# A change to a kernel

A Trainium2 kernel in raw Bass. Each change is traced through the code before it is run; then its result is given, and at the end why.

## The inputs

The reference program's inputs, by name, type and shape:

~~~text
L0_attn_x: float32 [4, 1024, 256]
L0_attn_q_w: float32 [256, 256]
L0_attn_k_w: float32 [256, 256]
L0_attn_v_w: float32 [256, 256]
L0_attn_q_b: float32 [256]
L0_attn_k_b: float32 [256]
L0_attn_v_b: float32 [256]
L0_attn_out_w: float32 [256, 256]
L0_attn_out_b: float32 [256]
L0_ffn_ln1_w: float32 [256]
L0_ffn_ln2_w: float32 [256]
L0_ffn_Wq: float32 [256, 256]
L0_ffn_Wk: float32 [256, 256]
L0_ffn_Wv: float32 [256, 256]
L0_ffn_Wo: float32 [256, 256]
L0_ffn_A: float32 [256, 16]
L0_ffn_B: float32 [16, 1024]
L0_ffn_W_in_base: float32 [1024, 256]
L0_ffn_W_up_base: float32 [1024, 256]
L0_ffn_W_down: float32 [256, 1024]
~~~

## The kernel

This version passes the check below. Parts that the changes do not touch are left out, as marked.

~~~python
from collections import namedtuple
from contextlib import ExitStack
import numpy as np
import concourse.bass as bass
from concourse import mybir
F32 = mybir.dt.float32
BF16 = mybir.dt.bfloat16
F32R = mybir.dt.float32r
ALU = mybir.AluOpType
ACT = mybir.ActivationFunctionType
AX = mybir.AxisListType
P = 128
B, S, D = 4, 1024, 256
H, HD = 16, 16
# ... lines 15 to 19 left out
CT = CH // P
HALVES = S // CH
GH = 4
GROUPS = B * H // GH
GD = GH * HD
NG = H // GH
ST = S // P
VW = 32
PARTS = 3
HALF = P // 2
# ... lines 30 to 35 left out
SLOTS = 2 * STACKS
# ... lines 37 to 50 left out
    def sb(self, name, shape, dt=F32, ctx=None):
        return (ctx or self.ctx).enter_context(self.nc.sbuf_tensor(name, shape, dt))
    def ps(self, name, shape, ctx, dt=F32):
        return ctx.enter_context(self.nc.psum_tensor(name, shape, dt))
    def sem(self, name):
        return self.ctx.enter_context(self.nc.semaphore(name))
def build(nc, a, out):
    with ExitStack() as ctx:
        p = Program(nc, ctx, a, out)
        p.q_scr = [nc.dram_tensor(f"q_scr{n}", (2, B * D, S), F32, kind="Internal").ap() for n in range(2)]
        p.k_scr = [nc.dram_tensor(f"k_scr{n}", (2, B * D, S), F32, kind="Internal").ap() for n in range(2)]
        p.v_scr = [nc.dram_tensor(f"v_scr{n}", (B * HALVES, P, CT * H * VW), F32, kind="Internal").ap() for n in range(2)]
        p.att_scr = [nc.dram_tensor(f"att_scr{n}", (GROUPS, S, GD), F32, kind="Internal").ap() for n in range(2)]
        p.u_scr = nc.dram_tensor("u_scr", (B * S, D), F32, kind="Internal").ap()
        p.zT_scr = nc.dram_tensor("zT_scr", (D, B * S), F32, kind="Internal").ap()
# ... lines 66 to 72 stand in the diff
        p.ks = [p.sb("k0", K_SHAPE, F32R)]
        p.va = [p.sb(f"v{s}", [P, ST, GH, VW]) for s in range(VSETS)]
# ... lines 75 to 83 stand in the diff
        with nc.Block() as block:
            with ExitStack() as early:
                p.ident_bf = p.sb("ident_bf", [P, P], BF16, early)
# ... lines 87 to 99 left out
def constants(p, block):
# ... lines 101 to 103 left out
    def load_x(sp, n):
        lo, hi = x_rows[n]
        sp.dma_start(p.x_all[:, lo // P:hi // P, :], p.a["x"][lo:hi, :].rearrange("(t p) c -> p t c", p=P)).then_inc(p.x_in[n], 16)
    p.load_x = load_x
    p.constants_set, p.ident_made, p.rows_clear = p.sem("constants_set"), p.sem("ident_made"), p.sem("rows_clear")
# ... lines 109 to 115 left out
    def _(pool):
        nc.gpsimd.memset(p.eps[:, 0:1], LN_EPS).then_inc(p.constants_set, 1)
        nc.gpsimd.memset(p.eps[:, 1:2], RMS_EPS).then_inc(p.constants_set, 1)
# ... lines 119 to 125 stand in the diff
                                    pattern=[[-1, P]], channel_multiplier=1).then_inc(made, 1)
        for form, step in ((0, -1), (1, 1)):
            nc.gpsimd.affine_select(out=p.causal[:, form, :], in_=p.causal[:, form, :], compare_op=ALU.is_ge, fill=MASKED, base=0,
                                    pattern=[[step, P]], channel_multiplier=-step).then_inc(shaped, 1)
        clear_rows(p, p.qs[0], p.ks[0], p.rows_clear)
    def place_constants(sp):
        sp.wait_ge(p.rows_clear, 2)
        set_ones(p, sp, p.ks[0], p.ones_in)
        sp.wait_ge(shaped, 3)
        for j in range(2):
            for half in range(2):
                to, of = slice(j * HALF, (j + 1) * HALF), slice(half * HALF, (half + 1) * HALF)
                sp.dma_start(p.pick[to, half, :], p.ident_bf[of, :]).then_inc(p.masks_in, 16)
                for form in range(2):
                    sp.dma_start(p.masks[form][to, half, :], p.causal[of, form, :]).then_inc(p.masks_in, 16)
    p.place_constants = place_constants
def clear_rows(p, q, k, done):
    p.nc.gpsimd.memset(q[:].bitcast(F32).rearrange("p c h t -> p (c h t)"), 0.0).then_inc(done, 1)
    p.nc.gpsimd.memset(k[:].bitcast(F32).rearrange("p h t -> p (h t)"), 0.0).then_inc(done, 1)
def set_ones(p, eng, k, done):
# ... lines 146 to 152 stand in the diff
def rows_in(w):
    return w.rearrange("(k p) n -> p k n", p=P)
def load_qk(p, sp, layer, g, q, k):
    for j in range(len(Q_HALVES)):
        load_part(p, sp, layer, g, q, k, j)
def load_part(p, sp, layer, g, q, k, j):
    s, of = g % SLOTS, min(g, GROUPS - 1)
    base, rows = s % 2 * HALF, slice(of * GD, (of + 1) * GD)
    to = slice(base + j * HD, base + (j + 1) * HD)
    for c in range(HALVES):
        sp.dma_start(q[to, c, :, :].bitcast(F32), p.q_scr[layer][Q_HALVES[j], rows, c * CH:(c + 1) * CH].rearrange("(h d) t -> d h t", d=HD)).then_inc(p.qk_in[layer][s], 16)
    sp.dma_start(k[to, :, :].bitcast(F32), p.k_scr[layer][K_HALVES[j], rows, :].rearrange("(h d) t -> d h t", d=HD)).then_inc(p.qk_in[layer][s], 16)
# ... lines 165 to 170 left out
def load_v(p, sp, layer, g):
    s, (b, hg) = g % VSETS, divmod(g, NG)
    for h in range(HALVES):
        sp.dma_start(p.va[s][:, h * CT:(h + 1) * CT, :, :].rearrange("p t h c -> p t (h c)"),
                     p.v_scr[layer][b * HALVES + h].rearrange("p (t n) -> p t n", t=CT)[:, :, hg * GH * VW:(hg + 1) * GH * VW]).then_inc(p.v_in[layer][s], 16)
def store_v(sp, scr, b, h, vout, stored):
    sp.dma_start(scr[bass.ds(b * HALVES + h, 1), :, :].rearrange("o p n -> p (o n)"), vout[:].rearrange("p t h c -> p (t h c)")).then_inc(stored, 16)
def project_rope(p, block):
    nc, a = p.nc, p.a
    with ExitStack() as ctx:
        def sb(name, shape, dt=F32):
            return p.sb("r_" + name, shape, dt, ctx)
        def sem(name):
            return p.sem("r_" + name)
        NAMES = ("v", "q", "qr", "k", "kr")
        w = sb("w", [P, len(NAMES), KC, D])
        w_half = [sb(f"w_{n}", [P, len(NAMES), KC, D], F32R) for n in ("hi", "lo")]
# ... lines 188 to 196 left out
        xnT = [[sb(f"xnT_{n}{h}", [P, KC, CH], F32R) for n in ("hi", "lo")] for h in range(2)]
# ... lines 198 to 260 left out
        def _(pool):
# ... lines 262 to 270 left out
            for j in range(len(NAMES)):
                pool.wait_ge(hi_made, j + 1)
                nc.gpsimd.tensor_tensor(w_half[1][:, j, :, :], w[:, j, :, :], w_half[0][:, j, :, :].bitcast(F32), ALU.subtract).then_inc(lo_made, 1)
# ... lines 274 to 276 left out
        def _(act):
# ... lines 278 to 291 left out
            def round_turned(b, h):
                act.wait_ge(t_done, chunk(b, h) + 1 + AHEAD)
                nc.scalar.copy(xnT[h][0][:], t_ps[:]).then_inc(hi_done, 1)
            def first_part(b, h, u):
# ... lines 296 to 298 left out
                nc.scalar.copy(parts[u][:, 0, :], t_sum[k][:]).then_inc(part_done[0], 1)
# ... lines 300 to 308 left out
            act.wait_ge(p.constants_set, 6)
# ... lines 310 to 313 left out
            for j in range(len(NAMES)):
                nc.scalar.copy(w_half[0][:, j, :, :], w[:, j, :, :]).then_inc(hi_made, 1)
# ... lines 316 to 319 left out
        def _(dve):
# ... lines 321 to 327 left out
            def invert(b, h):
                n = chunk(b, h)
                dve.wait_ge(sd_done, n + 1)
                nc.vector.reciprocal(rstd[h][:], sd[h][:]).then_inc(rstd_done, 1)
                dve.wait_ge(rstd_done, 2 * n + 1)
                nc.vector.scalar_tensor_tensor(shift[h][:], mv[h][:, :, 0], -1.0, rstd[h][:], ALU.mult, ALU.mult).then_inc(rstd_done, 1)
            def rest_turned(b, h):
                dve.wait_ge(hi_done, chunk(b, h) + 1)
                nc.vector.tensor_tensor(xnT[h][1][:], t_ps[:], xnT[h][0][:].bitcast(F32), ALU.subtract).then_inc(lo_done, 1)
            def turn_by_angle(b, h, u):
# ... lines 338 to 341 left out
                nc.vector.scalar_tensor_tensor(t_cos[k][:], pair_ps[k][:, 0, :], bias[:, j, m:m + 1], cos[:, cols],
                                               ALU.add, ALU.mult).then_inc(cos_done, 1)
                nc.vector.scalar_tensor_tensor(t_sin[k][:], pair_ps[k][:, 1, :], bias[:, j + 1, m:m + 1], sin[:, cols],
                                               ALU.add, ALU.mult).then_inc(sin_done, 1)
            def take_rest(b, h, u):
                k, n = u % 2, unit(b, h, u)
                dve.wait_ge(part_done[0], n + 1)
                nc.vector.tensor_tensor(parts[u][:, 1, :], t_sum[k][:], parts[u][:, 0, :].bitcast(F32), ALU.subtract).then_inc(part_done[1], 1)
# ... lines 350 to 389 left out
        def _(pe):
            def turn(b, h):
# ... lines 392 to 439 left out
def attention(p, block, layer, causal, before, behind):
    nc = p.nc
    va, att_scr, qk_in, v_in = p.va, p.att_scr[layer], p.qk_in[layer], p.v_in[layer]
    with ExitStack() as ctx:
        def sb(name, shape, dt=F32):
            return p.sb(f"a{layer}_" + name, shape, dt, ctx)
        def sem(name):
# ... lines 447 to 453 stand in the diff
        rest_max = sb("rest_max", [P, GH, CT]) if causal else None
        s_ps = [p.ps(f"a{layer}_s{j}", [P, CH], ctx) for j in range(3)]
        o_ps = p.ps(f"a{layer}_o_ps", [P, CH], ctx)
# ... lines 457 to 465 stand in the diff
        def pair_of(g):
            s = g % SLOTS
            return qs[s // 2], ks[s // 2], s % 2 * HALF
        last_copy = pair_of(GROUPS)
# ... lines 470 to 478 left out
        def pieces_of(g, kt, c):
            lo = first_q(kt, c)
            out = []
            if causal and c * CH + lo == kt * P:
                out.append((kt, 0, GH, lo, lo + P))
                lo += P
            if lo < CH:
                n = heads_a_bank(CH - lo)
                rest = [(kt, h, n, lo, CH) for h in range(0, GH, n)]
                out += [rest[h] for h in (0, 2, 1, 3)] if on_both(g, n) else rest
            return out
        def units_of(c):
            out = []
            for qt in range(c * CT, (c + 1) * CT):
                width = (qt + 1) * P if causal else S
                for lo in range(0, width, SLOT * CH):
                    hi = min(lo + SLOT * CH, width)
                    n = 1 if hi - lo > CH else min(GH, SLOT * heads_a_bank(hi - lo))
                    out += [(qt, h, n, lo, hi) for h in range(0, GH, n)]
            return out
        def ring_of(g, c):
            done_before = (g, 0) if c else (g - 1, 1)
            turned = (g + 1, 0) if c else (g, 1)
            units = units_of(c) if g + 1 < GROUPS else []
            tiles = key_tiles(c)
            columns = [GH * (CH - first_q(kt, c)) for kt in tiles]
            area = [n * (hi - lo) for qt, h, n, lo, hi in units]
            out, done, u = [], 0, 0
            for i, kt in enumerate(tiles):
                here = []
                done += columns[i]
                while u < len(units) and sum(area[:u + 1]) <= done:
                    here.append(("max", *units[u]))
                    u += 1
                if i == 0 and g >= 0 and turned[0] < GROUPS:
                    here.insert(1, ("turn", *turned))
                if i == 1 and done_before[0] >= 0:
                    here.append(("out", *done_before))
                if g == GROUPS - 1:
                    here += [("front", n) for n, at in enumerate(behind.FRONT) if at == (c, i)]
                out.append(here)
            assert u == len(units)
            return out
# ... lines 522 to 541 stand in the diff
        def bank_of(number):
            first = slot(number) * SLOT
            return ring[first // 2][:, first % 2:first % 2 + SLOT, :]
        piece_number, step_number, step_end = {}, {}, {}
        for g, c in halves:
            for kt in key_tiles(c):
                step_number[g, c, kt] = len(step_number)
# ... lines 549 to 568 stand in the diff
            before.buffers(sp)
            sp.wait_ge(rows_clear, 2)
            set_ones(p, sp, ks[1], ones_in)
            load_qk(p, sp, layer, 2, qs[1], ks[1])
            for g in range(GROUPS):
                place_max(g, 1)
                if g == 0:
                    load_qk(p, sp, layer, 3, qs[1], ks[1])
# ... lines 577 to 586 left out
                if g == NG + 1:
                    for c in range(HALVES):
                        sp.wait_ge(stored[c], 16 * NG)
                    behind.load_first(sp)
            store(GROUPS - 1, 1)
            for c in range(HALVES):
                sp.wait_ge(stored[c], 16 * GROUPS)
# ... lines 594 to 620 stand in the diff
                        number = front_number[behind.FRONT_ACT]
                        act.wait_ge(ring_full, number + 1)
                        behind.act_in_front(act, bank_of(number))
        @block.vector
        def _(dve):
            def maximum(g, number, qt, h, heads, lo, hi):
# ... lines 627 to 629 left out
                dve.wait_ge(ring_full, number + 1)
# ... lines 631 to 634 left out
                elif heads * width == CH:
                    scores = ps[:, 0, :].rearrange("p (n w) -> p n w", w=width)
                else:
                    scores = ps[:, :, 0:width]
# ... lines 639 to 681 stand in the diff
                for here in ring_of(g, c):
                    for entry in here:
                        take(g + 1, (g, c), entry)
        @block.tensor
        def _(pe):
            def mask(ps, base, form, opens):
                for half in (form, 1 - form):
                    cols = slice(half * HALF, P) if form == 0 else slice(0, (half + 1) * HALF)
                    rows, first = slice(base, base + HALF), half == form
# ... lines 691 to 694 left out
            def score(g, number, qt, h, heads, first, end):
# ... lines 696 to 701 left out
                for i in range(heads):
                    for lo in range(first, end, CH):
                        hi = min(end, lo + CH)
                        added = diagonal and not filled and hi == end
                        bank, at = ((lo - first) // CH, 0) if width > CH else (i // in_bank, i % in_bank * width)
                        yield hi - lo
                        if qt == h == i == lo == 0:
                            if g == 2:
                                pe.wait_ge(ones_in, 16 * 2)
# ... lines 711 to 717 stand in the diff
                            mask(ps[:, bank, :].rearrange("p (n w) -> p n w", n=in_bank), base, 0, True)
                        last = nc.tensor.matmul(ps[:, bank, at:at + hi - lo], q[rows, qt // CT, h + i, qt % CT * P:(qt % CT + 1) * P], k[rows, h + i, lo:hi],
# ... lines 720 to 722 left out
                last.then_inc(ring_full, 1)
            def keys_by_queries(g, c, kt):
                for piece in pieces_of(g, kt, c):
                    _, h, heads, lo, hi = piece
                    n, width = piece_number[g, c, piece], hi - lo
                    diagonal = causal and c * CH + lo == kt * P
                    q, k, base = last_copy if on_both(g, heads) and h >= GH // 2 else pair_of(g)
                    rows = slice(base, base + AROWS)
# ... lines 731 to 737 stand in the diff
                            pe.wait_ge(exp_done, n - SB + 1)
                        if diagonal and i == 0:
                            mask(s_ps[n % SB][:].rearrange("p (n w) -> p n w", n=heads), base, 1, True)
                        ps = s_ps[n % SB][:, i * width:(i + 1) * width]
                        last = nc.tensor.matmul(ps, k[rows, h + i, kt * P:(kt + 1) * P], q[rows, c, h + i, lo:hi],
# ... lines 743 to 754 stand in the diff
            def weigh(g, c, kt, queries=None):
                j, (lo, hi) = step_number[g, c, kt], queries or (first_q(kt, c), CH)
                pe.wait_ge(exp_done, step_end[g, c, kt])
                if kt == 0:
                    if g or c:
                        pe.wait_ge(o_copied, HALVES * g + c)
# ... lines 761 to 767 left out
            def ring_work(g, where, entries):
                for entry in entries:
                    number = ring_number[where, entry]
                    kind, *rest = entry
                    if kind == "max":
                        yield from score(g, number, *rest)
                    elif kind == "turn":
# ... lines 775 to 783 stand in the diff
                        yield 0
                        turn_out(*rest, number)
            def begin(products):
                return [products, next(products, None)]
# ... lines 788 to 835 left out
            pe.wait_ge(p.ones_in, 16 * 2)
# ... lines 837 to 851 left out
        last_bank, last_o = ring[0][:, 0, :], o_ps[:]
        def scored(eng):
            eng.wait_ge(s_full, len(piece_number))
        def last_copy_o(act):
            act.wait_ge(pv_done, steps_until(GROUPS - 1, 1))
# ... lines 857 to 863 stand in the diff
        def last_divide(dve):
# ... lines 865 to 876 stand in the diff
        def buffers_free(eng):
            for c in range(HALVES):
                eng.wait_ge(stored[c], 16 * GROUPS)
        return Ended(ring_read, pieces_read, buffers_free, scored, last_copy_o, last_turn, last_divide)
def load_attention(sp, scr, b, h, att, loaded):
    for hg in range(NG):
        sp.dma_start(att[:, :, hg * GD:(hg + 1) * GD],
                     scr[bass.ds(b * NG + hg, 1), h * CH:(h + 1) * CH, :].rearrange("o (t p) c -> p (o t) c", p=P)).then_inc(loaded, 16)
def tile_of(x, n):
    return x[:, bass.ds(n, 1), :].rearrange("p o c -> p (o c)")
class ProjectionInputs:
    def __init__(self, p, lasting):
        def sb(name, shape):
            return p.sb("f_" + name, shape, F32, lasting)
# ... lines 891 to 903 left out
        self.loaded, self.scaled = p.sem("f_w_loaded"), p.sem("f_w_scaled")
    def prepare(self, pool):
        nc, a = self.p.nc, self.p.a
        for n, t in self.w.items():
# ... lines 908 to 913 stand in the diff
            for kc in range(KC):
                t = self.w[name][:, kc, :]
# ... lines 916 to 921 stand in the diff
    def load_first(self, sp):
        for h in range(HALVES):
# ... lines 924 to 926 left out
    def front_products(self, pe, n, ps):
# ... lines 928 to 935 left out
        else:
            rows = ps.rearrange("p k (t c) -> p (k t) c", c=D)
            for t in range(CT):
                for kc in range(KC):
                    yield D
# ... lines 941 to 947 stand in the diff
        else:
# ... lines 949 to 955 stand in the diff
            for t in range(CT):
                nc.vector.bn_aggr(self.mv[0][0][:, t, :], self.stats[0][0][:, t, :]).then_inc(self.mv_done[0], 1)
def project_ffn(p, block, inputs, before):
    nc = p.nc
    with ExitStack() as ctx:
        def sb(name, shape, dt=F32):
            return p.sb("f_" + name, shape, dt, ctx)
        def sem(name):
            return p.sem("f_" + name)
# ... lines 965 to 1056 left out
        def _(act):
# ... lines 1058 to 1071 left out
            def front_copy(b, h):
                act.wait_ge(att_turned, chunk(b, h) + 1 + AHEAD)
                nc.scalar.copy(attT[h][:], attT_ps[:]).then_inc(attT_done, 1)
            def split(b, h, i):
                k, n = i % 2, unit(b, h, i)
                act.wait_ge(parts_free[i], 16 * (chunk(b, h) + 1))
                act.wait_ge(unit_done, n + 1)
                nc.scalar.copy(parts[i][:, 0, :], unit_ps[k][:]).then_inc(part_done[0], 1)
            def step(b, h, norms, front):
                act.wait_ge(zT_free[h], 16 * (b + 1))
                act.wait_ge(z_turned, chunk(b, h) + 1 + AHEAD)
                nc.scalar.copy(zT[h][:], zT_ps[:]).then_inc(zT_done, 1)
# ... lines 1084 to 1108 left out
        def _(dve):
# ... lines 1110 to 1118 left out
            def invert(b, h, j):
                n = chunk(b, h)
                dve.wait_ge(sd_done[j], n + 1)
                nc.vector.reciprocal(rstd[j][h][:], sd[j][h][:]).then_inc(rstd_done[j], 1)
            def take_y(b, h):
# ... lines 1124 to 1126 left out
                nc.vector.tensor_tensor(y[h][:], row_ps[:], obias[:].unsqueeze(1).broadcast_to([P, CT, D]), ALU.add).then_inc(y_done, 1)
                dve.wait_ge(y_done, n + 2)
                moments(b, h, 0, lambda tile, t: y[h][:, t, :], None)
            def norm_y(b, h):
# ... lines 1131 to 1133 left out
                for t in range(CT):
                    nc.vector.tensor_scalar(yn[h][:, t, :], y[h][:, t, :], mv[0][h][:, t, 0:1], rstd[0][h][:, t:t + 1],
                                            ALU.subtract, ALU.mult).then_inc(yn_done, 1)
            def norm_x1(b, h):
# ... lines 1138 to 1140 left out
                nc.vector.tensor_tensor(scaled[h][:], mv[1][h][:, :, 1], rstd[1][h][:], ALU.mult).then_inc(scaled_done, 1)
                dve.wait_ge(scaled_done, n + 1)
                nc.vector.tensor_tensor(square[h][:], scaled[h][:], rstd[1][h][:], ALU.mult).then_inc(square_done, 1)
                dve.wait_ge(u_free[h], 16 * (b + 1))
                for t in range(CT):
                    nc.vector.tensor_scalar(u[h][:, t, :], tile_of(p.x_all, n * CT + t), mv[1][h][:, t, 0:1],
                                            rstd[1][h][:, t:t + 1], ALU.subtract, ALU.mult).then_inc(u_done, 1)
            def take_rest(b, h, i):
                k, n = i % 2, unit(b, h, i)
                dve.wait_ge(part_done[0], n + 1)
                nc.vector.tensor_tensor(parts[i][:, 1, :], unit_ps[k][:], parts[i][:, 0, :].bitcast(F32), ALU.subtract).then_inc(part_done[1], 1)
            def step(b, h, norms, front):
# ... lines 1153 to 1158 left out
                nc.vector.tensor_copy(vout[h][:, :, :, 0:HD], row_ps[:].rearrange("p t (h c) -> p t h c", c=HD)).then_inc(v_copied, 1)
# ... lines 1160 to 1183 left out
        def _(pe):
            def turn(ps, src, done):
# ... lines 1186 to 1188 left out
                last.then_inc(done, 1)
# ... lines 1190 to 1193 left out
            def by_tokens(srcT, weight, done):
# ... lines 1195 to 1198 left out
                last.then_inc(done, 1)
# ... lines 1200 to 1246 left out
class FfnWeights:
    def __init__(self, p, lasting, passing):
        def sb(name, shape, dt=F32, ctx=lasting):
            return p.sb("g_" + name, shape, dt, ctx)
        self.p = p
        shapes = {"gate": [P, KC, F], "up": [P, KC, F], "down": [P, FC, D], "a": [P, KC, P]}
        self.hi = {n: sb(f"hi_{n}", shape, F32R) for n, shape in shapes.items()}
        self.lo = {n: sb(f"lo_{n}", shape, F32R) for n, shape in shapes.items()}
# ... lines 1255 to 1261 left out
        self.whole = sb("whole", [P, KC * F])
# ... lines 1263 to 1274 left out
        self.loaded, self.stepped = p.sem("g_w_loaded"), p.sem("g_w_stepped")
# ... lines 1276 to 1278 left out
    def prepare(self, pool):
        nc, a, whole = self.p.nc, self.p.a, self.whole
        def step(instruction):
            self.steps += 1
            instruction.then_inc(self.stepped, 1)
            pool.wait_ge(self.stepped, self.steps)
# ... lines 1285 to 1299 stand in the diff
        self.split(step, "a", whole[:, 0:KC * P])
# ... lines 1301 to 1313 stand in the diff
    FRONT_ACT = 3
    def front_products(self, pe, n, ps):
        nc = self.p.nc
# ... lines 1317 to 1328 left out
        else:
            for kc in range(KC):
                yield CH
                last = nc.tensor.matmul(ps[:, 0, :], self.woa[:, kc, :], self.attT[:, kc, :], start=kc == 0, stop=kc == KC - 1)
# ... lines 1333 to 1339 stand in the diff
        elif n <= KC:
            self.ready(dve)
# ... lines 1342 to 1348 stand in the diff
        nc.vector.tensor_copy(parts, mod).then_inc(self.modh_first, 1)
        dve.wait_ge(self.modh_first, n + 1)
        nc.vector.tensor_tensor(mod, mod, parts, ALU.subtract).then_inc(self.modh_second, 1)
# ... lines 1352 to 1355 left out
        nc.vector.tensor_tensor(parts[Q3, :], mod[Q3, :], mid[Q3, :], ALU.subtract).then_inc(self.modh_packed, 1)
# ... lines 1357 to 1365 left out
    def split(self, step, name, whole):
        hi, lo = (t[name][:].rearrange("p k n -> p (k n)") for t in (self.hi, self.lo))
        step(self.p.nc.gpsimd.tensor_copy(hi, whole))
        step(self.p.nc.gpsimd.tensor_tensor(lo, whole, hi.bitcast(F32), ALU.subtract))
    def products(self, name):
        hi, lo = self.hi[name], self.lo[name]
        return ((hi, 0), (hi, 1), (lo, 0))
def feed_forward(p, block, w, before):
    nc = p.nc
    with ExitStack() as ctx:
        def sb(name, shape, dt=F32):
            return p.sb("g_" + name, shape, dt, ctx)
        def sem(name):
            return p.sem("g_" + name)
        v_set = [t[:].rearrange("p t h c -> p (t h c)") for t in p.va]
        zT = [[sb(f"zT_{n}{h}", [P, KC, CH], F32R) for n in ("hi", "lo")] for h in range(2)]
# ... lines 1382 to 1439 left out
        def _(pool):
            def z_lo(b, h):
                pool.wait_ge(z_hi_done, chunk(b, h) + 1)
                nc.gpsimd.tensor_tensor(zT[h][1][:], whole_zT[h], zT[h][0][:].bitcast(F32), ALU.subtract).then_inc(z_lo_done, 1)
            def step(this, following):
                b, h = this
                for f in range(FC):
# ... lines 1447 to 1449 left out
                    nc.gpsimd.tensor_tensor(hidden[1][:, f, :], product[f % 2], hidden[0][:, f, :].bitcast(F32), ALU.subtract).then_inc(hidden_done, 1)
# ... lines 1451 to 1459 left out
        def _(act):
            def z_hi(b, h):
                act.wait_ge(chunk_in[h], 16 * C_LOADS * (b + 1))
                nc.scalar.copy(zT[h][0][:], whole_zT[h]).then_inc(z_hi_done, 1)
# ... lines 1464 to 1468 left out
            def round_hidden(b, h, f):
# ... lines 1470 to 1473 left out
                nc.scalar.copy(hidden[0][:, f, :], product[f % 2]).then_inc(hi_done, 1)
            def turned(b, h):
                act.wait_ge(t_done, chunk(b, h) + 1)
                nc.scalar.copy(attT, t_ps[:]).then_inc(attT_done, 1)
# ... lines 1478 to 1499 left out
        def _(dve):
            def modulate(b, h):
                n = chunk(b, h)
                dve.wait_ge(mod_done, n + 1)
                nc.vector.scalar_tensor_tensor(mod, mod, MOD_SCALE, t_ps[:, 1, :], ALU.mult, ALU.mult).then_inc(modh_done, 1)
# ... lines 1505 to 1547 left out
        def _(pe):
            def turn(b, h):
# ... lines 1550 to 1606 left out
def constant_arrays():
# ... lines 1608 to 1614 left out
    turned = np.arange(D) // HD * HD + (np.arange(D) % HD + half) % HD
# ... lines 1616 to 1622 left out
def kernel(**inputs):
# ... lines 1624 to 1631 left out
    cos, sin, turned = constant_arrays()
# ... lines 1633 to 1655 left out
~~~

## The check

Each version is built for the chip and then run in the instruction-level simulator with its race detector on. The run must end, and the outputs must be finite and agree with the reference within bounds. A version can fail by a data race, a semaphore race, a deadlock, NaN or inf, wrong values, a read of memory that it has not written, or a refusal by the build. The simulator fills memory that was never written with NaN and refuses most reads of bytes that still belong to an earlier tile.

## Change 1, to the kernel above

~~~diff
--- before.py
+++ after.py
@@ -66,7 +66,7 @@
         p.ident = p.sb("ident", [P, P])
         p.pick = p.sb("pick", [P, 2, P], BF16)
         p.masks = [p.sb(f"mask{n}", [P, 2, P], BF16) for n in range(2)]
-        p.ones = p.sb("ones", [2, HALF])
+        p.minus = p.sb("minus", [2, HALF])
         p.eps = p.sb("eps", [P, 2])
         p.x_all = p.sb("x_all", [P, B * ST, D])
         p.qs = [p.sb("q0", Q_SHAPE, F32R)]
@@ -75,9 +75,9 @@
         p.qk_in = [[p.sem(f"qk_in{n}_{s}") for s in range(SLOTS)] for n in range(2)]
         p.v_in = [[p.sem(f"v_in{n}_{s}") for s in range(VSETS)] for n in range(2)]
         p.row_max = [p.sb(f"rmax{j}", [P, HALVES, GH, CT]) for j in range(2)]
-        p.neg_max = [p.sb(f"negmax{c}", [GH * CT, 2, P], F32R) for c in range(HALVES)]
+        p.max_parts = [p.sb(f"maxparts{c}", [GH * CT, 2, P], F32R) for c in range(HALVES)]
         p.o_sb = [p.sb(f"o{c}", [P, CH]) for c in range(HALVES)]
-        p.rden = [p.sb(f"rden{c}", [P, CT * GH]) for c in range(HALVES)]
+        p.rden = p.sb("rden", [P, CT * GH])
         p.o_out = [p.sb(f"oout{c}", [P, CT * GH, HD]) for c in range(HALVES)]
         p.ones_in = p.sem("ones_in")
         p.waits_apart = p.sem("waits_apart")
@@ -119,7 +119,7 @@
         nc.gpsimd.memset(p.ident[:], 0.0).then_inc(p.constants_set, 1)
         nc.gpsimd.memset(p.ident_bf[:], 0.0).then_inc(p.constants_set, 1)
         nc.gpsimd.memset(p.causal[:], 0.0).then_inc(p.constants_set, 1)
-        nc.gpsimd.memset(p.ones[:], 1.0).then_inc(p.constants_set, 1)
+        nc.gpsimd.memset(p.minus[:], -1.0).then_inc(p.constants_set, 1)
         pool.wait_ge(p.constants_set, 6)
         for m, made in ((p.ident, p.ident_made), (p.ident_bf, shaped)):
             nc.gpsimd.affine_select(out=m[:], in_=m[:], compare_op=ALU.not_equal, fill=1.0, base=0,
@@ -146,7 +146,7 @@
     for j in range(2):
         rows = slice(j * HALF + SROWS, j * HALF + AROWS)
         eng.dma_start(k[rows, :, :].bitcast(F32).rearrange("o h (r c) -> o (h r) c", c=HALF),
-                      p.ones[:].unsqueeze(1).broadcast_to([2, 2 * GH * ST, HALF])).then_inc(done, 16)
+                      p.minus[:].unsqueeze(1).broadcast_to([2, 2 * GH * ST, HALF])).then_inc(done, 16)
 def wait_apart(p, eng, sem, value):
     eng.wait_ge(sem, value)
     eng.sem_inc(p.waits_apart, 1)
@@ -447,7 +447,7 @@
             return p.sem(f"a{layer}_" + name)
         qs, ks = ([first, sb(n, shape, F32R)] for n, first, shape in (("q", p.qs[0], Q_SHAPE), ("k", p.ks[0], K_SHAPE)))
         probs = [sb(f"p{j}", [P, GH, CH]) for j in range(2)]
-        row_max, neg_max, o_sb, rden, o_out = p.row_max, p.neg_max, p.o_sb, p.rden, p.o_out
+        row_max, max_parts, o_sb, rden, o_out = p.row_max, p.max_parts, p.o_sb, p.rden, p.o_out
         ring = [p.ps(f"a{layer}_ring{j}", [P, 2, CH], ctx) for j in range(2)]
         SLOT = 1 if causal else 2
         RING = 4 // SLOT
@@ -457,9 +457,10 @@
         rows_clear = sem("rows_clear")
         ring_full, ring_free = sem("ring_full"), sem("ring_free")
         rest_done = sem("rest_done") if causal else None
-        neg_hi_done, neg_in = sem("neg_hi_done"), [sem(f"neg_in{c}") for c in range(HALVES)]
+        split_done, placed = sem("split_done"), [sem(f"placed{c}") for c in range(HALVES)]
         s_full, exp_done, pv_done = sem("s_full"), sem("exp_done"), sem("pv_done")
-        o_copied, rden_done, ones_in = sem("o_copied"), sem("rden_done"), sem("ones_in")
+        o_copied, divided, rden_done, ones_in = sem("o_copied"), sem("divided"), sem("rden_done"), sem("ones_in")
+        turned_free = sem("turned_free")
         stored = [sem(f"stored{c}") for c in range(HALVES)]
         LOADS = 3 * len(Q_HALVES)
         SB = len(s_ps)
@@ -522,20 +523,23 @@
         halves = [(g, c) for g in range(GROUPS) for c in range(HALVES)]
         first_ring = [("max", *u) for u in units_of(0)] + [("max", *u) for u in units_of(1)]
         first_ring.insert(len(units_of(0)) + 1, ("turn", 0, 0))
-        ring_number, ring_end, turn_after = {}, {}, {}
-        n_ring = 0
-        for entry in first_ring:
-            ring_number[-1, entry] = n_ring
-            n_ring += 1
-        turn_after[0, 0], turn_after[0, 1] = len(units_of(0)), n_ring
-        for g, c in halves:
-            for here in ring_of(g, c):
-                for entry in here:
-                    ring_number[(g, c), entry] = n_ring
-                    n_ring += 1
+        ring_number, turn_after = {}, {}
+        read = []
+        taken = copied = 0
+        for where in [-1] + halves:
+            for entry in first_ring if where == -1 else sum(ring_of(*where), []):
+                ring_number[where, entry] = len(read)
+                if entry[0] in ("turn", "out"):
+                    copied += 1
+                    read.append((turned_free, copied))
+                else:
+                    taken += 1
+                    read.append((ring_free, taken))
                     if entry[0] == "max":
-                        turn_after[g + 1, c] = n_ring
-        last_out = n_ring
+                        c = entry[1] // CT
+                        turn_after[0 if where == -1 else where[0] + 1, c] = taken
+        last_out = len(read)
+        read.append((ring_free, taken + 1))
         front_number = {entry[1]: n for (where, entry), n in ring_number.items() if entry[0] == "front"}
         def slot(number):
             return (number - last_out) % RING
@@ -549,20 +553,26 @@
                 for piece in pieces_of(g, kt, c):
                     piece_number[g, c, piece] = len(piece_number)
                 step_end[g, c, kt] = len(piece_number)
+        def turn_number(g, c):
+            where = -1 if (g, c) == halves[0] else (g - 1, 1) if c == 0 else (g, 0)
+            return ring_number[where, ("turn", g, c)]
+        def out_number(g, c):
+            return ring_number[(g + 1, 0) if c else (g, 1), ("out", g, c)]
         def steps_until(g, c):
             return step_number[g, c, key_tiles(c)[-1]] + 1
         @block.sync
         def _(sp):
             def place_max(g, c):
-                where = (-1, ("turn", g, c)) if (-1, ("turn", g, c)) in ring_number else ((g - 1, 1) if c == 0 else (g, 0), ("turn", g, c))
-                sp.wait_ge(ring_free, ring_number[where] + 1)
+                sp.wait_ge(split_done, 2 * (HALVES * g + c + 1))
                 for q, _, base in [pair_of(g)] + ([last_copy] if g == GROUPS - 1 else []):
                     for j in range(2):
                         sp.dma_start(q[base + SROWS + j:base + SROWS + j + 1, c, :, :].bitcast(F32).rearrange("o h (t q) -> o (h t) q", q=P),
-                                     neg_max[c][:, j, :].bitcast(F32)).then_inc(neg_in[c], 16)
+                                     max_parts[c][:, j, :].bitcast(F32)).then_inc(placed[c], 16)
             def store(g, c):
-                at = ((g + 1, 0) if c else (g, 1), ("out", g, c))
-                sp.wait_ge(ring_free, (ring_number[at] if at in ring_number else last_out) + 1)
+                if (g, c) != halves[-1]:
+                    sp.wait_ge(divided, HALVES * g + c + 1)
+                else:
+                    sp.wait_ge(*read[last_out])
                 sp.dma_start(att_scr[g, c * CH:(c + 1) * CH, :].rearrange("(t p) c -> p t c", p=P),
                              o_out[c][:].rearrange("p (t h) c -> p t (h c)", h=GH)).then_inc(stored[c], 16)
             place_max(0, 0)
@@ -594,27 +604,67 @@
         @block.gpsimd
         def _(pool):
             before.buffers(pool)
+            def split(g, c):
+                whole, hi, lo = max_parts[c][:, 1, :].bitcast(F32), max_parts[c][:, 0, :], max_parts[c][:, 1, :]
+                n = 2 * (HALVES * g + c)
+                pool.wait_ge(*read[turn_number(g, c)])
+                nc.gpsimd.tensor_copy(hi, whole).then_inc(split_done, 1)
+                pool.wait_ge(split_done, n + 1)
+                nc.gpsimd.tensor_tensor(lo, whole, hi.bitcast(F32), ALU.subtract).then_inc(split_done, 1)
+            def divide(g, c):
+                o_t = o_sb[c][:].rearrange("p (n c) -> p n c", c=VW)
+                pool.wait_ge(*read[out_number(g, c)])
+                if g:
+                    pool.wait_ge(stored[c], 16 * g)
+                nc.gpsimd.tensor_tensor(o_out[c][:], o_t[:, :, 0:HD], o_t[:, :, HD].unsqueeze(2).to_broadcast([P, CT * GH, HD]),
+                                        ALU.divide).then_inc(divided, 1)
             clear_rows(p, qs[1], ks[1], rows_clear)
-            behind.prepare(pool)
+            split(0, 0)
+            portions = behind.prepare(pool)
+            for g, c in halves:
+                for kind, *of in sum(ring_of(g, c), []):
+                    if kind == "turn":
+                        split(*of)
+                    elif kind == "out":
+                        divide(*of)
+                if c:
+                    next(portions, None)
+            assert next(portions, None) is None
         @block.scalar
         def _(act):
-            def exps(g, c, kt):
+            def exps(g, c, kt, between=None):
                 j = step_number[g, c, kt]
                 if j >= 2:
                     act.wait_ge(pv_done, j - 1)
-                for piece in pieces_of(g, kt, c):
+                for i, piece in enumerate(pieces_of(g, kt, c)):
                     _, h, heads, lo, hi = piece
                     n = piece_number[g, c, piece]
                     act.wait_ge(s_full, n + 1)
                     nc.scalar.activation(probs[j % 2][:, h:h + heads, lo:hi], s_ps[n % SB][:, 0:heads * (hi - lo)].rearrange("p (n w) -> p n w", n=heads),
                                          ACT.Exp, scale=SCALE).then_inc(exp_done, 1)
+                    if between and i == between[0]:
+                        copy_turned(*between[1:])
+            def copy_turned(kind, g, c):
+                number = turn_number(g, c) if kind == "turn" else out_number(g, c)
+                act.wait_ge(ring_full, number + 1)
+                if kind == "turn":
+                    if g:
+                        act.wait_ge(placed[c], 32 * g)
+                    nc.scalar.copy(max_parts[c][:, 1, :].bitcast(F32), bank_of(number)[0:GH * CT, 0, 0:P]).then_inc(turned_free, 1)
+                else:
+                    nc.scalar.copy(o_sb[c][:], bank_of(number)[:, 0, :]).then_inc(turned_free, 1)
             def copy_o(g, c):
                 act.wait_ge(pv_done, steps_until(g, c))
+                if g:
+                    act.wait_ge(divided, HALVES * (g - 1) + c + 1)
                 nc.scalar.copy(o_sb[c][:], o_ps[:]).then_inc(o_copied, 1)
             before.buffers(act)
+            copy_turned("turn", 0, 0)
             for g, c in halves:
+                turned = {entry[0]: entry for here in ring_of(g, c) for entry in here if entry[0] in ("turn", "out")}
                 for i, kt in enumerate(key_tiles(c)):
-                    exps(g, c, kt)
+                    exps(g, c, kt, (2, *turned["turn"]) if i == 0 and "turn" in turned else
+                         (0, *turned["out"]) if i == 2 and "out" in turned else None)
                     if i == 0 and (g or c):
                         copy_o(*((g, 0) if c else (g - 1, 1)))
                     if g == GROUPS - 1 and behind.FRONT_ACT is not None and behind.FRONT[behind.FRONT_ACT] == (c, i):
@@ -639,43 +689,21 @@
                 if causal and (qt, h, heads, lo, hi) == units_of(1)[-1]:
                     nc.vector.tensor_reduce(out, scores, AX.X, ALU.max).then_inc(rest_done, 1)
                     dve.wait_ge(rest_done, g + 1)
-                    dve.wait_ge(ring_free, number)
+                    dve.wait_ge(ring_free, read[number][1] - 1)
                     both = row_max[g % 2][:, 1, :, :]
                     nc.vector.tensor_tensor(both, both, rest_max[:], ALU.max).then_inc(ring_free, 1)
                 else:
                     nc.vector.tensor_reduce(out, scores, AX.X, ALU.max).then_inc(ring_free, 1)
-            def negate(g, c, number):
-                ps = bank_of(number)[0:GH * CT, 0, 0:P]
-                dve.wait_ge(ring_full, number + 1)
-                if g:
-                    dve.wait_ge(neg_in[c], 32 * g)
-                nc.vector.tensor_scalar(neg_max[c][:, 0, :], ps, -1.0, None, ALU.mult).then_inc(neg_hi_done, 1)
-                dve.wait_ge(neg_hi_done, HALVES * g + c + 1)
-                nc.vector.scalar_tensor_tensor(neg_max[c][:, 1, :], ps, -1.0, neg_max[c][:, 0, :].bitcast(F32),
-                                               ALU.mult, ALU.subtract).then_inc(ring_free, 1)
-            def divide(g, c, number):
-                o_t = bank_of(number)[:, 0, :].rearrange("p (n c) -> p n c", c=VW)
-                dve.wait_ge(ring_full, number + 1)
-                if g:
-                    dve.wait_ge(stored[c], 16 * g)
-                nc.vector.reciprocal(rden[c][:], o_t[:, :, HD]).then_inc(rden_done, 1)
-                dve.wait_ge(rden_done, HALVES * g + c + 1)
-                nc.vector.tensor_tensor(o_out[c][:], o_t[:, :, 0:HD], rden[c][:].unsqueeze(2).to_broadcast([P, CT * GH, HD]),
-                                        ALU.mult).then_inc(ring_free, 1)
             def take(g, where, entry):
                 number = ring_number[where, entry]
                 kind, *rest = entry
                 if kind == "max":
                     maximum(g, number, *rest)
-                elif kind == "turn":
-                    negate(*rest, number)
                 elif kind == "front":
                     dve.wait_ge(ring_full, number + 1)
                     if number == front_number[0]:
                         dve.wait_ge(pv_done, steps_until(GROUPS - 2, 1))
-                    behind.take_front(dve, *rest, bank_of(number), ring_free, number)
-                else:
-                    divide(*rest, number)
+                    behind.take_front(dve, *rest, bank_of(number), ring_free, read[number][1] - 1)
             for entry in first_ring:
                 take(0, -1, entry)
             for g, c in halves:
@@ -711,7 +739,7 @@
                             pe.wait_ge(qk_in[g % SLOTS], 16 * LOADS * (g // SLOTS + 1))
                         if i == 0 and lo == first:
                             if number >= RING:
-                                pe.wait_ge(ring_free, number - RING + 1)
+                                pe.wait_ge(*read[number - RING])
                             else:
                                 before.ring(pe, slot(number) * SLOT // 2)
                         if filled and i % in_bank == 0:
@@ -731,7 +759,7 @@
                     for i in range(heads):
                         yield width
                         if kt == 0 and i == 0 and piece == pieces_of(g, kt, c)[0]:
-                            pe.wait_ge(neg_in[c], 32 * (g + 1 if g < GROUPS - 1 else g + 2))
+                            pe.wait_ge(placed[c], 32 * (g + 1 if g < GROUPS - 1 else g + 2))
                             if g == GROUPS - 1 and c == 0:
                                 pe.wait_ge(qk_in[GROUPS % SLOTS], 16 * LOADS * (GROUPS // SLOTS + 1))
                         if i == 0 and n >= SB:
@@ -743,12 +771,13 @@
                                                 start=not diagonal, stop=not diagonal or i == heads - 1)
                     last.then_inc(s_full, 1)
             def turn_max(g, c, number):
-                pe.wait_ge(ring_free, max(turn_after[g, c], number - RING + 1))
+                pe.wait_ge(ring_free, turn_after[g, c])
+                pe.wait_ge(*read[number - RING])
                 nc.tensor.transpose(bank_of(number)[0:GH * CT, 0, 0:P], row_max[g % 2][:, c, :, :].rearrange("p h t -> p (h t)"),
                                     p.ident[:]).then_inc(ring_full, 1)
             def turn_out(g, c, number):
                 pe.wait_ge(o_copied, HALVES * g + c + 1)
-                pe.wait_ge(ring_free, number - RING + 1)
+                pe.wait_ge(*read[number - RING])
                 for t in range(CT):
                     last = nc.tensor.transpose(bank_of(number)[:, 0, t * P:(t + 1) * P], o_sb[c][:, t * P:(t + 1) * P], p.ident[:])
                 last.then_inc(ring_full, 1)
@@ -775,9 +804,9 @@
                         yield 0
                         turn_max(*rest, number)
                     elif kind == "front":
-                        pe.wait_ge(ring_free, number - RING + 1)
+                        pe.wait_ge(*read[number - RING])
                         if rest[0]:
-                            pe.wait_ge(ring_free, front_number[rest[0] - 1] + 1)
+                            pe.wait_ge(*read[front_number[rest[0] - 1]])
                         last = yield from behind.front_products(pe, *rest, bank_of(number))
                         last.then_inc(ring_full, 1)
                     else:
@@ -857,7 +886,7 @@
             p.nc.scalar.copy(o_sb[1][:], last_o).then_inc(o_copied, 1)
         def last_turn(pe):
             pe.wait_ge(o_copied, HALVES * GROUPS)
-            pe.wait_ge(ring_free, last_out - RING + 1)
+            pe.wait_ge(*read[last_out - RING])
             for t in range(CT):
                 last = p.nc.tensor.transpose(last_bank[:, t * P:(t + 1) * P], o_sb[1][:, t * P:(t + 1) * P], p.ident[:])
             last.then_inc(ring_full, 1)
@@ -865,12 +894,13 @@
             o_t = last_bank.rearrange("p (n c) -> p n c", c=VW)
             dve.wait_ge(ring_full, last_out + 1)
             dve.wait_ge(stored[1], 16 * (GROUPS - 1))
-            p.nc.vector.reciprocal(rden[1][:], o_t[:, :, HD]).then_inc(rden_done, 1)
-            dve.wait_ge(rden_done, HALVES * GROUPS)
-            p.nc.vector.tensor_tensor(o_out[1][:], o_t[:, :, 0:HD], rden[1][:].unsqueeze(2).to_broadcast([P, CT * GH, HD]),
+            p.nc.vector.reciprocal(rden[:], o_t[:, :, HD]).then_inc(rden_done, 1)
+            dve.wait_ge(rden_done, 1)
+            p.nc.vector.tensor_tensor(o_out[1][:], o_t[:, :, 0:HD], rden[:].unsqueeze(2).to_broadcast([P, CT * GH, HD]),
                                       ALU.mult).then_inc(ring_free, 1)
         def ring_read(pe, j):
-            pe.wait_ge(ring_free, last_out if j else last_out + 1)
+            for number in range(last_out - RING + 1, last_out if j else last_out + 1):
+                pe.wait_ge(*read[number])
         def pieces_read(pe):
             pe.wait_ge(exp_done, len(piece_number))
             pe.wait_ge(o_copied, len(halves))
@@ -908,6 +938,7 @@
             pool.dma_start(t[:], rows_in(a["w_" + n])).then_inc(self.loaded, 16)
         pool.dma_start(self.ln1[:], a["ln1"]).then_inc(self.loaded, 16)
         pool.dma_start(self.obias[:], a["out_bias"]).then_inc(self.loaded, 16)
+        yield
         pool.wait_ge(self.loaded, 16 * 6)
         done = 0
         for name in ("q2", "k2", "v2"):
@@ -916,6 +947,7 @@
                 nc.gpsimd.tensor_scalar(t, t, self.ln1[:, kc:kc + 1], None, ALU.mult).then_inc(self.scaled, 1)
                 done += 1
                 pool.wait_ge(self.scaled, done)
+            yield
     def ready(self, eng):
         eng.wait_ge(self.loaded, 16 * 6)
         eng.wait_ge(self.scaled, 3 * KC)
@@ -941,7 +973,7 @@
                     last = nc.tensor.matmul(rows[:, t, :], self.attT[0][:, kc, t * P:(t + 1) * P], self.w["out"][:, kc, :],
                                             start=kc == 0, stop=kc == KC - 1)
         return last
-    def take_front(self, dve, n, ps, ring_free, number):
+    def take_front(self, dve, n, ps, ring_free, taken):
         nc = self.p.nc
         if n == 0:
             nc.vector.tensor_copy(self.attT[0][:], ps).then_inc(ring_free, 1)
@@ -949,7 +981,7 @@
             self.ready(dve)
             rows = ps.rearrange("p k (t c) -> p (k t) c", c=D)
             nc.vector.tensor_tensor(self.y[0][:], rows, self.obias[:].unsqueeze(1).broadcast_to([P, CT, D]), ALU.add).then_inc(ring_free, 1)
-            dve.wait_ge(ring_free, number + 1)
+            dve.wait_ge(ring_free, taken + 1)
             for t in range(CT):
                 nc.vector.bn_stats(self.stats[0][0][:, t, :], self.y[0][:, t, :]).then_inc(self.stats_done[0], 1)
             dve.wait_ge(self.stats_done[0], CT)
@@ -1285,15 +1317,17 @@
         loads = [(self.o[:], rows_in(a["w_o"])), (self.a_in[:], rows_in(a["a"])), (self.ln2[:], a["ln2"]), (self.masks[:], a["b_masks"])]
         for t, src in loads:
             pool.dma_start(t, src).then_inc(self.loaded, 16)
-        pool.wait_ge(self.loaded, 16 * len(loads))
         for j, n in enumerate(("gate", "up", "down")):
             src = rows_in(a["w_" + n])
             pool.dma_start(whole[:].rearrange("p (k n) -> p k n", k=src.shape[1]), src).then_inc(self.loaded, 16)
+            yield
             pool.wait_ge(self.loaded, 16 * (len(loads) + j + 1))
             if n != "down":
                 for kc in range(KC):
                     step(nc.gpsimd.tensor_scalar(whole[:, kc * F:(kc + 1) * F], whole[:, kc * F:(kc + 1) * F], self.ln2[:, kc:kc + 1], None, ALU.mult))
+                yield
             self.split(step, n, whole[:])
+        yield
         step(nc.gpsimd.tensor_copy(self.a[:], self.a_in[:].unsqueeze(2).broadcast_to([P, KC, REPS, R])))
         for kc in range(KC):
             step(nc.gpsimd.tensor_scalar(whole[:, kc * P:(kc + 1) * P], self.a[:, kc, :, :].rearrange("p r c -> p (r c)"), self.ln2[:, kc:kc + 1], None, ALU.mult))
@@ -1301,13 +1335,16 @@
         rep, rest, part = whole[:, 0:F], whole[:, F:2 * F], self.b_part
         for j in range(REPS):
             pool.dma_start(rep[j * R:(j + 1) * R, :], a["b"]).then_inc(self.loaded, 16)
+        yield
         pool.wait_ge(self.loaded, 16 * (len(loads) + 3 + REPS))
         step(nc.gpsimd.tensor_copy(part[0], rep))
         step(nc.gpsimd.tensor_tensor(rest, rep, part[0], ALU.subtract))
         step(nc.gpsimd.tensor_copy(part[1], rest))
         step(nc.gpsimd.tensor_tensor(part[2], rest, part[1], ALU.subtract))
+        yield
         for j in range(PARTS):
             step(nc.gpsimd.tensor_scalar(part[j], part[j], self.masks[:, j:j + 1], None, ALU.mult))
+        yield
         step(nc.gpsimd.tensor_tensor(part[0], part[0], part[1], ALU.add))
         step(nc.gpsimd.tensor_tensor(self.b[:], part[0], part[2], ALU.add))
     FRONT = ((0, 0), (0, 2), (0, 3), (1, 3))
@@ -1333,7 +1370,7 @@
         return last
     def act_in_front(self, act, ps):
         self.p.nc.scalar.activation(self.mod, ps[:, 0, :], ACT.Tanh).then_inc(self.mod_done, 1)
-    def take_front(self, dve, n, ps, ring_free, number):
+    def take_front(self, dve, n, ps, ring_free, taken):
         nc = self.p.nc
         if n == 0:
             nc.vector.tensor_copy(self.woa.rearrange("p k n -> p (k n)"), ps[:, 0, 0:KC * P]).then_inc(ring_free, 1)
@@ -1342,7 +1379,7 @@
             nc.vector.tensor_copy(self.attT[:, n - 1, :], ps[:, 0, :]).then_inc(ring_free, 1)
         else:
             dve.wait_ge(self.mod_done, 1)
-            dve.wait_ge(ring_free, number)
+            dve.wait_ge(ring_free, taken)
             dve.sem_inc(ring_free, 1)
     def pack(self, dve, n, h):
         nc, parts, mod, mid = self.p.nc, self.modh_parts[h], self.mod, self.modh_mid
~~~

### Trace

1. Hunks in order.
 - `ones` becomes `minus`, [2, HALF]. `neg_max` becomes `max_parts`. `rden` shrinks from two tensors to one. The memset writes -1.0, and `set_ones` copies it into the k rows.
 - Semaphores: `neg_hi_done`/`neg_in` become `split_done`/`placed`. `divided` and `turned_free` are new.
 - Numbering: `read[number]` gives (semaphore, count). `turn_after` now counts only DVE reads. `turn_number` and `out_number` are new.
 - SP: `place_max` waits `split_done`; `store` waits `divided`.
 - Pool: `split` and `divide` are new, with `prepare` run as a generator.
 - ACT: `copy_turned` is new, and `copy_o` waits `divided`.
 - DVE: `negate` and `divide` go, and counts come from `read`.
 - PE: every ring wait by number uses `read[...]`.
 - Tail: `last_turn`, `last_divide` and `ring_read` are adapted. Both `prepare` bodies gain yields; `take_front` takes `taken`.

2. Sign. Formerly q rows held -max in two parts and k rows held 1. Now q rows hold `hi` and `lo` of max and k rows hold -1, so the product is still -(hi + lo). `p.minus` is written as one of the six `constants_set` increments, as `ones` was. Values are unchanged.

3. Ring counts. Does `read` follow the real increments? DVE increments `ring_free` once per max and once per front, in entry order; `take` does nothing for turn and out. The causal last max waits `read[number][1] - 1`, which is all earlier DVE reads. The activation front waits `taken` and increments once. Since `taken` advances only for max and front, these agree. `turn_after[g, c]` takes the count at the last max with `entry[1] // CT == c`, and the key for `-1` is group 0. Closed.

4. `turned_free` order. In `ring_of(g, c)` the turn is at i = 0 and the out at i = 1. ACT copies the turn after piece index 2 of i = 0 and the out after piece index 0 of i = 2. Causal (c=0, kt=0) has the diagonal piece plus four of width 384, so index 2 exists. Width 512 gives four pieces, and index 2 exists. Causal c = 0 has four key tiles, so i = 2 exists. The order turn(0,0), turn(0,1), turn(1,0), out(0,0) matches `copied`. ACT is strict FIFO by the Trainium skill's TensorE page.

5. Could ACT block inside `exps` before PE has issued the turn? PE piece n needs `exp_done` n - 2, so PE can run three pieces past the ones exponentiated. The turn is the second ring entry of step 0. The PE interleaving loop is in lines left out, so this is not decided here; nothing printed shows a cycle.

6. `max_parts`. ACT writes part 1 after `placed[c] >= 32*g`. Pool waits `turned_free`, writes part 0, waits `split_done >= n+1`, then writes part 1 over itself with the same pattern. SP waits `split_done >= 2*(2g+c+1)`: 2 for (0,0), 4 for (0,1), 64 for (15,1). The next ACT write is behind the DMAs that followed the split. PE's waits on `placed` keep the old counts: 32*(g+1), and 32*17 for the last group. Pool touches only SBUF, as the Trainium skill's PSUM page requires. Closed.

7. `o_sb` in the middle, g = 1, c = 0. `copy_o(1,0)` waits `divided >= 1`, then writes. PE transposes after `o_copied >= 3`. ACT waits `ring_full` and overwrites `o_sb[0]`. Pool waits `turned_free` and divides into `o_out[0]` after `stored[0] >= 16`. SP waits `divided >= 3`. The next writer, `copy_o(2,0)`, waits `divided >= 3`. Closed for every call of `copy_o`.

8. `o_sb` at the end. `copy_o` is called with (g,0) when c = 1 and (g-1,1) when c = 0, so its last call is (15,0). Output (15,1) is copied by `last_copy_o`, whose whole body is `act.wait_ge(pv_done, steps_until(GROUPS - 1, 1))` followed directly by `p.nc.scalar.copy(o_sb[1][:], last_o)`; the hunk at 857 shows no line between. It writes `o_sb[1]`. Who read `o_sb[1]` last? Before the change PE did, through transposes. Now Pool also reads it, in `divide(14, 1)`, the 30th increment of `divided`. Does anything order that read before the ACT write?

9. Test of direct waits. The last ACT wait on `divided` is in `copy_o(15,0)`: 2*14 + 0 + 1 = 29. That covers divide(14,0), not (14,1). In `ring_of(15, 0)` Pool does split(15,1) first and divide(14,1) second, so `split_done` = 64 also precedes the read, and with it `placed[1]` for (15,1).

10. Test of indirect waits. `pv_done` comes from PE, which for (15,1) waits `placed`, `exp_done` and `o_copied >= 31`. The ring slot of out(14,1) is released by `turned_free`, an ACT increment made before Pool divides. The printed waits on divided 30 and its product are `store(14,1)` on SP, then `stored[1] >= 16*15` in `last_divide`. That DVE wait follows `last_turn`, which itself needs `last_copy_o`. `buffers_free` needs 16*16, later still. The fronts wait on `prepare`: the projection body has 4 yields and the FFN body 9, so its tenth resumption, at g = 9, finishes it, well before (14,1). Pool's divide(15,0) follows, but its result is awaited only by `store(15,0)`.

11. Could SP carry the order? Iteration 15 begins with `place_max(15,1)`, the last placement. The store calls inside the loop are in lines left out; a store of (14,1) after that placement gives PE nothing it awaits. The caller of `last_copy_o` is also left out, but the function itself has no such wait, and a wait for every store there would be circular.

12. Remaining places. `last_divide` waits `rden_done >= 1` on the single `rden`: one increment a layer, correct. `o_out[1]` is covered by stored[1] >= 240. `ring_read` waits each of the last numbers. `ALU.divide` on Pool has SBUF operands; the Trainium skill does not say whether the op is refused. The dropped wait on the first FFN loads is covered, since gate waits 16*5 over five DMAs. Space shrinks.

13. Weighing. Counts, signs and slots hold. The fault is `o_sb[1]`: Pool reads it in divide(14,1) and ACT overwrites it in `last_copy_o` with no wait between. The read usually finishes far earlier in time, so values would be right, but a detector of unordered accesses should report it in the first attention layer's end. The forecast is a data race, with the PE interleaving and a refused Pool divide as lesser doubts.

Verdict before the run: it fails with a data race (chance of passing: 13 in 100).

### Result

The version was refused by the build.

~~~text
AssertionError: tensor_tensor on nc.gpsimd: divide with in0 dt.float32, in1 dt.float32 and out dt.float32 has no Pool-engine datapath: with a floating-point out the Pool engine runs only pow, or add, subtract and mult on floating-point inputs (neuron-cc: NCC_IBIR766 "the Pool engine only supports pow/add/subtract/mult for float TensorTensor", or NCC_IXCG966 / NCC_IXCG083 when in0 is a 32- or 64-bit integer); use nc.vector.tensor_tensor
  line 92, in build: scores = attention(p, block, 0, causal=False, before=rope, behind=inputs)
  line 604, in attention: @block.gpsimd
  line 629, in _: divide(*of)
  line 619, in divide: nc.gpsimd.tensor_tensor(o_out[c][:], o_t[:, :, 0:HD], o_t[:, :, HD].unsqueeze(2).to_broadcast([P, CT * GH, HD]),
~~~

## Trying a fix

The build stops at line 619: `divide` hands `nc.gpsimd.tensor_tensor` an `ALU.divide` with float32 inputs and output. By the message, Pool with a floating-point output runs only pow, or add, subtract and mult. The change replaced DVE's reciprocal and mult by it; step 12 left the op open. A repair must divide on Pool by pow with -1, in place in `o_sb`, then mult. `divided` and `turned_free` also add two semaphores a layer against the 256 on the core (overview), of which some are reserved, likely too many. Pool's splits and divides follow the order of `turned_free`, two increments each, so `split_done` can count both at `2 * read[...][1]`; `ring_free` can serve for `rden_done`. For the race of steps 8 to 11, `last_copy_o` must wait for `divide(14, 1)`.

~~~diff
--- before.py
+++ after.py
@@ -67,5 +67,5 @@
         p.pick = p.sb("pick", [P, 2, P], BF16)
         p.masks = [p.sb(f"mask{n}", [P, 2, P], BF16) for n in range(2)]
-        p.minus = p.sb("minus", [2, HALF])
+        p.minus = p.sb("minus", [P, HALF])
         p.eps = p.sb("eps", [P, 2])
         p.x_all = p.sb("x_all", [P, B * ST, D])
@@ -147,5 +147,5 @@
         rows = slice(j * HALF + SROWS, j * HALF + AROWS)
         eng.dma_start(k[rows, :, :].bitcast(F32).rearrange("o h (r c) -> o (h r) c", c=HALF),
-                      p.minus[:].unsqueeze(1).broadcast_to([2, 2 * GH * ST, HALF])).then_inc(done, 16)
+                      p.minus[0:2, :].unsqueeze(1).broadcast_to([2, 2 * GH * ST, HALF])).then_inc(done, 16)
 def wait_apart(p, eng, sem, value):
     eng.wait_ge(sem, value)
@@ -460,5 +460,5 @@
         split_done, placed = sem("split_done"), [sem(f"placed{c}") for c in range(HALVES)]
         s_full, exp_done, pv_done = sem("s_full"), sem("exp_done"), sem("pv_done")
-        o_copied, divided, rden_done, ones_in = sem("o_copied"), sem("divided"), sem("rden_done"), sem("ones_in")
+        o_copied, ones_in = sem("o_copied"), sem("ones_in")
         turned_free = sem("turned_free")
         stored = [sem(f"stored{c}") for c in range(HALVES)]
@@ -540,5 +540,5 @@
                         turn_after[0 if where == -1 else where[0] + 1, c] = taken
         last_out = len(read)
-        read.append((ring_free, taken + 1))
+        read.append((ring_free, taken + 2))
         front_number = {entry[1]: n for (where, entry), n in ring_number.items() if entry[0] == "front"}
         def slot(number):
@@ -564,5 +564,5 @@
         def _(sp):
             def place_max(g, c):
-                sp.wait_ge(split_done, 2 * (HALVES * g + c + 1))
+                sp.wait_ge(split_done, 2 * read[turn_number(g, c)][1])
                 for q, _, base in [pair_of(g)] + ([last_copy] if g == GROUPS - 1 else []):
                     for j in range(2):
@@ -571,5 +571,5 @@
             def store(g, c):
                 if (g, c) != halves[-1]:
-                    sp.wait_ge(divided, HALVES * g + c + 1)
+                    sp.wait_ge(split_done, 2 * read[out_number(g, c)][1])
                 else:
                     sp.wait_ge(*read[last_out])
@@ -607,5 +607,5 @@
             def split(g, c):
                 whole, hi, lo = max_parts[c][:, 1, :].bitcast(F32), max_parts[c][:, 0, :], max_parts[c][:, 1, :]
-                n = 2 * (HALVES * g + c)
+                n = 2 * read[turn_number(g, c)][1] - 2
                 pool.wait_ge(*read[turn_number(g, c)])
                 nc.gpsimd.tensor_copy(hi, whole).then_inc(split_done, 1)
@@ -617,6 +617,8 @@
                 if g:
                     pool.wait_ge(stored[c], 16 * g)
+                nc.gpsimd.tensor_tensor(o_t[:, :, HD], o_t[:, :, HD], p.minus[:, 0:CT * GH], ALU.pow).then_inc(split_done, 1)
+                pool.wait_ge(split_done, 2 * read[out_number(g, c)][1] - 1)
                 nc.gpsimd.tensor_tensor(o_out[c][:], o_t[:, :, 0:HD], o_t[:, :, HD].unsqueeze(2).to_broadcast([P, CT * GH, HD]),
-                                        ALU.divide).then_inc(divided, 1)
+                                        ALU.mult).then_inc(split_done, 1)
             clear_rows(p, qs[1], ks[1], rows_clear)
             split(0, 0)
@@ -657,5 +659,5 @@
                 act.wait_ge(pv_done, steps_until(g, c))
                 if g:
-                    act.wait_ge(divided, HALVES * (g - 1) + c + 1)
+                    act.wait_ge(split_done, 2 * read[out_number(g - 1, c)][1])
                 nc.scalar.copy(o_sb[c][:], o_ps[:]).then_inc(o_copied, 1)
             before.buffers(act)
@@ -884,4 +886,5 @@
         def last_copy_o(act):
             act.wait_ge(pv_done, steps_until(GROUPS - 1, 1))
+            act.wait_ge(split_done, 2 * read[out_number(GROUPS - 2, 1)][1])
             p.nc.scalar.copy(o_sb[1][:], last_o).then_inc(o_copied, 1)
         def last_turn(pe):
@@ -895,6 +898,6 @@
             dve.wait_ge(ring_full, last_out + 1)
             dve.wait_ge(stored[1], 16 * (GROUPS - 1))
-            p.nc.vector.reciprocal(rden[:], o_t[:, :, HD]).then_inc(rden_done, 1)
-            dve.wait_ge(rden_done, 1)
+            p.nc.vector.reciprocal(rden[:], o_t[:, :, HD]).then_inc(ring_free, 1)
+            dve.wait_ge(ring_free, read[last_out][1] - 1)
             p.nc.vector.tensor_tensor(o_out[1][:], o_t[:, :, 0:HD], rden[:].unsqueeze(2).to_broadcast([P, CT * GH, HD]),
                                       ALU.mult).then_inc(ring_free, 1)
~~~

Pow and mult are in the message's list, and the semaphores a layer return to the number of the passing kernel. `minus` takes no more space, since a tensor's bytes are reserved on all partitions. Pool alone increments `split_done` and DVE alone `ring_free`, so each count names one event, and the new ACT wait closes the `o_sb[1]` race without a cycle. The doubts are left-out uses of the dropped names, the simulator's pow and the interleaving of step 5. Chance of passing: 72 in 100.

The patched version passed the check.

The run confirms that pow and mult on Pool are accepted and that the values stay within bounds; the patched version was not run on a chip. The patch cures the fault: the refused operation is gone and the division stays on Pool. It gives up the separate `divided` and `rden_done` counts, each divide on Pool becomes two instructions with a wait between them, and ACT's last copy waits for `divide(14, 1)`. The text before the run says that a repair must use pow in place; that is one repair, and the removed code's `nc.vector.reciprocal` and multiply are another. That wait and the saved semaphores were not tested alone. "Likely too many" is a guess at left-out lines.

## Why change 1 failed

The rule comes from the message: on the Pool engine the ALU operation and the dtypes together decide whether a `tensor_tensor` exists, so operands in SBUF are not enough. The refusal needs no schedule and no count. Before the change the Vector engine protected these lines: it ran `reciprocal` into `rden[c]` and then `ALU.mult`, so no division was asked of Pool.

On a chip. The build refuses this version, so no program exists and nothing reaches a chip.

The trace in hindsight. The false step is 13, which forecasts a data race and puts a refused Pool divide among its lesser doubts. Step 12 checked that the operands of `ALU.divide` lie in SBUF and left the operation itself open. The printed code pointed to the danger. The Pool `tensor_tensor` calls of the passing kernel that are printed use only `ALU.subtract` and `ALU.add`, and the removed code divided by `nc.vector.reciprocal` and a multiply. A new operation on that engine was the riskiest line of the change. A refusal by the build also comes before any race. Step 5 calls the turn the second ring entry of step 0; in the last group `units` is empty, so the turn is the first entry there, which decides nothing here.

Steps 8 to 11 found a second fault, the overwrite of `o_sb[1]`. No run shows it, since the failing version was never built, and it rests on left-out lines as well: the store calls in SP's loop and the caller of `last_copy_o`. Steps 9 and 10 hold by the printed lines: `divide(14, 1)` gives increment 30, and `copy_o(15, 0)` waits only for 29. The patched version orders the two accesses: `last_copy_o` waits for `split_done` at `2 * read[out_number(GROUPS - 2, 1)][1]`, the count after that divide's mult.

To carry over. When a change moves arithmetic to `nc.gpsimd.tensor_tensor`, check the ALU operation together with the dtypes as well as the memory of the operands. By this message Pool with a floating-point output runs only pow, or add, subtract and mult on floating-point inputs. A float32 divide is refused there, while the patched version's `ALU.pow` with -1 and `ALU.mult` on Pool are accepted.
